# Mamba-2 mixer block followed by a gated mixture-of-experts feed-forward layer

A Trainium2 kernel in raw Bass, and a series of changes to it. Each change is traced through the code, then its result is given.

The first blocks normalise the input and run the mixer over 8 groups and 4 pairs of batches, with `add_proj` summing each group's output projection into `outT`. The second stage transposes `outT` through PSUM for a norm and a residual, computes the routing weights, and sets `outT` back to zero on `gpsimd` once the transposes are counted on `s_tr`. The expert block then runs `hidden_tiles` over 17 hidden tiles of 4 token chunks: `tensor` multiplies, `scalar` and `gpsimd` split values into high and low parts, and `vector` adds each projection from PSUM banks 6 and 7 into `outT`. A last block transposes `outT`, normalises it, adds the residual and stores the result. Each engine follows its own instruction list, and semaphore counts order the engines against each other.

## The inputs

The reference program's inputs, by name, type and shape:

~~~text
L0_attn_hidden_states: float32 [8, 256, 256]
L0_attn_in_proj_w: float32 [10304, 256]
L0_attn_conv_w: float32 [6144, 4]
L0_attn_conv_b: float32 [6144]
L0_attn_dt_bias: float32 [64]
L0_attn_A_log: float32 [64]
L0_attn_D: float32 [64]
L0_attn_norm_w: float32 [4096]
L0_attn_out_proj_w: float32 [256, 4096]
L0_ffn_gate_w: float32 [8, 256]
L0_ffn_expert_fc1: float32 [8, 176, 256]
L0_ffn_expert_fc2: float32 [8, 176, 256]
L0_ffn_expert_proj: float32 [8, 256, 176]
L0_ffn_shared_fc1: float32 [704, 256]
L0_ffn_shared_fc2: float32 [704, 256]
L0_ffn_shared_proj: float32 [256, 704]
L0_ffn_shared_gate_w: float32 [1, 256]
~~~

## The kernel

This version passes the check below. Parts that the changes do not touch are left out, as marked.

~~~python
import concourse.bass as bass
from concourse import mybir
from contextlib import ExitStack
def mamba_moe_sandwich_kernel(nc, x_d, wx_d, wz_d, wo_d, par_d, wdt_d, dtb_d, alog_d,
                              wf_d, wg_d, sq_const_d, mask_d, tie_d, neg_hot_d, f_hot_d, out_d):
    fp32, f32r, bf16 = mybir.dt.float32, mybir.dt.float32r, mybir.dt.bfloat16
    ALU = mybir.AluOpType
    ACT = mybir.ActivationFunctionType
    AX = mybir.AxisListType
    NBATCH, SEQ, HID = 8, 256, 256
    TOK = NBATCH * SEQ
    TILES = TOK // 128
    KH = HID // 128
    GROUPS, HPG, P = 8, 8, 64
    HEADS = GROUPS * HPG
    CT = HPG * P // 128
    CONVT = CT + 2
    TAPS = 4
    PAIRS = NBATCH // 2
    UT = 2 * SEQ
    PARTS = 3
    LROWS = PARTS * HPG
    DROWS = LROWS + PARTS
    INTER = HEADS * P
    E, ROUTES = 8, 9
    FT = 17
    CROWS = PARTS * ROUTES
    CHUNKS = TOK // UT
    EPS = 1e-5
    NPAR = CONVT * TAPS + CONVT + CT + CT
    PA = CONVT * TAPS + CONVT
    ZBANK = (1, 0, 1, 0)
    BLK = 3
    outer = ExitStack()
    with outer:
        def sem(name):
            return outer.enter_context(nc.semaphore(name))
        def need(eng, s, value):
            if isinstance(value, int) and value <= 0:
                return
            eng.wait_ge(s, value)
        cs_parts = nc.dram_tensor("cs_parts", (GROUPS, LROWS, NBATCH * BLK * 128), bf16, kind="Internal").ap()
        def make_sb(stack):
            return lambda name, shape, dt: stack.enter_context(nc.sbuf_tensor(name, shape, dt))
        sb = make_sb(outer)
        PS = outer.enter_context(nc.psum_tensor("PS", [128, 8, 512], fp32))
# ... lines 47 to 64 left out
        L = sb("L", [DROWS, 2, BLK * 128], bf16)
        R = sb("R", [DROWS, 2, HPG, 256], bf16)
# ... lines 67 to 110 left out
        QT = TILES // 4
        with nc.Block() as block:
            @block.sync
            def _(sp):
                for i in range(4):
                    sp.dma_start(x_v[:, QT * i:QT * i + QT, :], xd_v[:, QT * i:QT * i + QT, :]).then_inc(s_x0[i], 16)
                for dst, src in ((ident, sq_const_d[:, 0:128]), (umask, sq_const_d[:, 128:256]),
                                 (sufmask, sq_const_d[:, 256:384]), (mask, mask_d), (dtb, dtb_d),
                                 (alog, alog_d), (neg_hot, neg_hot_d)):
                    sp.dma_start(dst[:, :], src).then_inc(s_c0, 16)
                sp.dma_start(wdt_raw[:, :, :], wdt_d.rearrange("p (k n) -> p k n", k=KH)).then_inc(s_c0, 16)
                sp.dma_start(praw[:, :], par_d[0, :, :]).then_inc(s_par, 16)
                sp.dma_start(wraw[:, :], wx_d[0, :, :]).then_inc(s_raw, 16)
                sp.wait_ge(s_p, PARTS)
                for i in range(PARTS):
                    for g in range(GROUPS):
                        sp.dma_start(cs_parts[g, HPG * i:HPG * i + HPG, :],
                                     csp[i][HPG * g:HPG * g + HPG, :]).then_inc(s_scr, 16)
                sp.wait_ge(s_scr, 16 * PARTS * GROUPS)
            @block.gpsimd
            def _(pool):
                pool.memset(epsc[:, :], EPS).then_inc(s_ms, 1)
                pool.memset(ssq[:, :], 0.0).then_inc(s_ms, 1)
                pool.memset(L[:, :, :], 1.0).then_inc(s_ms, 1)
                pool.wait_ge(s_xn, 4)
                pool.memset(outT[:, :, :], 0.0).then_inc(s_ms, 1)
            @block.vector
            def _(dve):
# ... lines 139 to 170 left out
                dve.tensor_tensor(v[:, :].rearrange("p (t h) -> p t h", h=HEADS),
                                  PS[:, 0:2, :].rearrange("p b (t h) -> p (b t) h", h=HEADS),
                                  dtb[:, :].unsqueeze(1).to_broadcast([128, TILES, HEADS]), ALU.add).then_inc(s_v, 1)
                dve.wait_ge(s_a, 2)
                dve.tensor_scalar(w[:, :], e[:, :], 1.0, None, ALU.add).then_inc(s_v, 1)
                dve.wait_ge(s_v, 2)
                dve.scalar_tensor_tensor(r[:, :], w[:, :], -1.0, e[:, :], ALU.add, ALU.subtract).then_inc(s_v, 1)
                dve.reciprocal(q[:, :], w[:, :]).then_inc(s_v, 1)
                dve.wait_ge(s_v, 4)
                dve.tensor_tensor(q[:, :], r[:, :], q[:, :], ALU.mult).then_inc(s_v, 1)
                dve.wait_ge(s_a, 3)
                dve.wait_ge(s_v, 5)
                dve.tensor_tensor(lnw[:, :], lnw[:, :], q[:, :], ALU.subtract).then_inc(s_v, 1)
                dve.wait_ge(s_v, 6)
                dt_flat = dt_sb[:, :, :, :].rearrange("p t g h -> p (t g h)")
                dve.scalar_tensor_tensor(dt_flat, v[:, :], 0.0, lnw[:, :], ALU.max, ALU.add).then_inc(s_v, 1)
                dve.wait_ge(s_v, 7)
                dve.wait_ge(s_a, 4)
                dve.scalar_tensor_tensor(r[:, :].rearrange("p (t h) -> p t h", h=HEADS),
                                         dt_flat.rearrange("p (t h) -> p t h", h=HEADS), -1.0,
                                         expA[:, :].unsqueeze(1).to_broadcast([128, TILES, HEADS]),
                                         ALU.mult, ALU.mult).then_inc(s_v, 1)
                psum = PS[0:HEADS, :, 0:BLK * 128]
                for i in range(PARTS - 1):
# ... lines 195 to 202 left out
            def _(act):
                act.wait_ge(s_ms, 1)
                for i in range(4):
                    act.wait_ge(s_stat, 2 * i + 2)
                    act.activation(std[:, QT * i:QT * i + QT], mv[:, QT * i:QT * i + QT, 1], ACT.Sqrt,
                                   bias=epsc[:, 0:1]).then_inc(s_sqrt, 1)
                act.wait_ge(s_c0, 16 * 8)
                act.activation(wdt_hi[:, :, :], wdt_raw[:, :, :], ACT.Copy).then_inc(s_wdt, 1)
                for n in range(4 * KH):
                    i, k = n // KH, n % KH
                    act.wait_ge(s_xt, n + 1)
                    act.activation(xnT_hi[:, k, 512 * i:512 * i + 512], PS[:, n, :], ACT.Copy).then_inc(s_hi0, 1)
                v, e, w, lnw, r, q = dtw
                act.wait_ge(s_v, 1)
                act.activation(e[:, :], v[:, :], ACT.Abs).then_inc(s_a, 1)
                act.wait_ge(s_a, 1)
                act.activation(e[:, :], e[:, :], ACT.Exp, scale=-1.0).then_inc(s_a, 1)
                act.wait_ge(s_v, 2)
                act.activation(lnw[:, :], w[:, :], ACT.Ln).then_inc(s_a, 1)
                act.activation(expA[:, :], alog[:, :], ACT.Exp).then_inc(s_a, 1)
                act.wait_ge(s_cs, 1)
                act.activation(csp[0][:, :].rearrange("p (b n) -> p b n", b=NBATCH),
                               PS[0:HEADS, :, 0:BLK * 128], ACT.Copy).then_inc(s_p, 1)
                for i in range(1, PARTS):
                    act.wait_ge(s_r, i)
                    act.activation(csp[i][:, :], csr[i - 1][:, :], ACT.Copy).then_inc(s_p, 1)
            @block.tensor
            def _(pe):
                pe.wait_ge(s_c0, 16 * 8)
                for i in range(4):
                    pe.wait_ge(s_xn, i + 1)
                    for k in range(KH):
                        for t in range(QT):
                            mm = pe.transpose(PS[:, KH * i + k, 128 * t:128 * t + 128],
                                              xn[:, QT * i + t, 128 * k:128 * k + 128], ident[:, :])
                        mm.then_inc(s_xt, 1)
                pe.wait_ge(s_wdt, 2)
                pe.wait_ge(s_lo0, 4 * KH)
                for t in range(TILES):
                    n = 0
                    for lhs, rhs in ((xnT_hi, wdt_hi), (xnT_hi, wdt_lo), (xnT_lo, wdt_hi)):
                        for k in range(KH):
                            mm = pe.matmul(PS[:, t // 8, HEADS * (t % 8):HEADS * (t % 8) + HEADS],
                                           lhs[:, k, 128 * t:128 * t + 128], rhs[:, k, :],
                                           start=(n == 0), stop=(n == 3 * KH - 1))
                            n += 1
                mm.then_inc(s_dtp, 1)
                pe.wait_ge(s_v, 8)
                dA = dtw[4]
                for b in range(NBATCH):
                    for blk, (c, m) in enumerate(((0, umask), (0, sufmask), (1, umask))):
                        t = 2 * b + c
                        mm = pe.matmul(PS[0:HEADS, b, 128 * blk:128 * blk + 128],
                                       dA[:, HEADS * t:HEADS * t + HEADS], m[:, :], start=True, stop=True)
                mm.then_inc(s_cs, 1)
# ... lines 258 to 262 left out
        BC = sb("BC", [128, 2, 2, UT], fp32)
        acc = sb("acc", [128, 3, UT], fp32)
        xdt = sb("xdt", [128, 2, 2, HPG, P], fp32)
        M = sb("M", [128, 2, BLK, HPG, 128], fp32)
# ... lines 267 to 286 left out
        PT = PS[:, 4, :]
        PY = PS[:, 5, :].rearrange("p (c t) -> p c t", c=2)
        PD = PS[:, 2:4, :]
# ... lines 290 to 294 left out
        with nc.Block() as block:
            @block.sync
            def _(sp):
                def load_lr(g, q, b, bt):
                    need(sp, d_done, BLK * (bt - 2) + BLK)
                    n = 2 * q + b
                    src = cs_parts[g, :, BLK * 128 * n:BLK * 128 * n + BLK * 128]
                    sp.dma_start(L[0:LROWS, b, :], src).then_inc(l_in[b], 16)
                    rows = src.rearrange("(p h) t -> p h t", h=HPG)
                    for c in range(2):
                        sp.dma_start(R[LROWS:DROWS, b, :, 128 * c:128 * c + 128],
                                     rows[:, :, 256 * c:256 * c + 128]).then_inc(r_in[b], 16)
                load_lr(0, 0, 0, 0)
                load_lr(0, 0, 1, 1)
                sp.wait_ge(wx_lo_done, CONVT)
                sp.dma_start(wraw[:, 0:KH * CT * 128], wz_d[0, :, :]).then_inc(s_raw, 16)
                sp.wait_ge(wz_lo_done, CT)
                sp.dma_start(wraw[:, 0:CT * HID], wo_d[0, :, :]).then_inc(s_raw, 16)
                def body(g, last):
                    for q in range(PAIRS):
                        u = PAIRS * g + q
                        for b in range(2):
                            if not (last and q == PAIRS - 1):
                                nq = (q + 1) % PAIRS
                                load_lr(g + 1 if q == PAIRS - 1 else g, nq, b, 2 * u + b + 2)
                            if last:
                                continue
                            if q == 1 and b == 0:
                                sp.wait_ge(wo_lo_done, CT * (g + 1))
                                sp.wait_ge(pd_done, g + 1)
                                sp.dma_start(praw[:, :], par_d[g + 1, :, :]).then_inc(s_par, 16)
                                sp.dma_start(wraw[:, :], wx_d[g + 1, :, :]).then_inc(s_raw, 16)
                            if q == 3 and b == 0:
                                sp.wait_ge(wx_lo_done, CONVT * (g + 2))
                                sp.dma_start(wraw[:, 0:KH * CT * 128], wz_d[g + 1, :, :]).then_inc(s_raw, 16)
                            if q == 3 and b == 1:
                                sp.wait_ge(wz_lo_done, CT * (g + 2))
                                sp.dma_start(wraw[:, 0:CT * HID], wo_d[g + 1, :, :]).then_inc(s_raw, 16)
                groups(sp, body)
            @block.tensor
            def _(pe):
# ... lines 336 to 351 left out
                def c_by_b(u, up, b, bt):
# ... lines 353 to 357 left out
                    pe.matmul(PT[:, 256:384], BC[:, up, 0, t + 128:t + 256], BC[:, up, 1, t + 128:t + 256],
                              start=True, stop=True).then_inc(cb_done, 1)
                def decay(u, b, bt, blk):
                    if blk == 0:
                        pe.wait_ge(l_in[b], 16 * (u + 1))
# ... lines 363 to 369 left out
                def turn_x(u, up, b, bt, c):
# ... lines 371 to 378 left out
                    mm.then_inc(t_done, 1)
                def y_t(par, bt, half):
                    if half == 0:
                        pe.wait_ge(m_done, BLK * bt + BLK)
                        pe.wait_ge(xdt_done, 2 * bt + 2)
                    need(pe, y_done, 2 * bt + half)
# ... lines 385 to 464 left out
            def _(act):
# ... lines 466 to 482 left out
                def z_silu(u, ct):
                    act.wait_ge(z_done, CT * u + ct + 1)
                    need(act, gy_done, 4 * u - 1 + ct // 2)
                    act.activation(sz[:, ct, :], PS[:, ZBANK[ct], :], ACT.Silu).then_inc(zs_done, 1)
                def decay_exp(bt, blk):
                    n = BLK * bt + blk
                    act.wait_ge(d_done, n + 1)
                    act.activation(PD, PD, ACT.Relu, scale=-1.0).then_inc(clamp_done, 1)
                    act.wait_ge(clamp_done, n + 1)
                    act.activation(PD, PD, ACT.Exp, scale=-1.0).then_inc(exp_done, 1)
                def square(bt, half):
                    n = 2 * bt + half
# ... lines 495 to 533 left out
                def body(g, last):
                    for q in range(PAIRS):
# ... lines 536 to 576 left out
                        decay_exp(bt, 1)
                        if q == 2 and not last:
                            for k in range(3):
                                split_x(g + 1, k)
# ... lines 581 to 587 left out
                        if ahead:
                            for k in range(3, CONVT):
                                conv_silu(vp, v, k)
                        if q == 3 and not last:
                            for ct in range(CT):
                                split_z(g + 1, ct)
                groups(act, body)
                end = 2 * PAIRS * GROUPS
                for half in range(2):
                    square(end - 1, half)
                    gated_hi(PAIRS * GROUPS - 1, 1, end - 1, half)
            @block.vector
            def _(dve):
                def mask_cb(bt):
                    dve.wait_ge(cb_done, bt + 1)
                    need(dve, m_done, BLK * bt)
                    dve.tensor_tensor(cbm[:, :], PT[:, 0:BLK * 128], mask[:, :], ALU.mult).then_inc(cbm_done, 1)
                def conv(g, v, k):
                    n = CONVT * v + k
                    dve.wait_ge(t0_done, n + 1)
                    dve.wait_ge(pa_done, g + 1)
                    src = PS[:, k % 2, :].rearrange("p (b t) -> p b t", b=2)
                    dst = acc[:, k % 3, :].rearrange("p (b t) -> p b t", b=2)
                    for i, s in enumerate(range(1, TAPS)):
                        if i:
                            dve.wait_ge(tap_link, 2 * n + i)
                        dve.scalar_tensor_tensor(dst[:, :, s:SEQ], src[:, :, 0:SEQ - s],
                                                 par_a[:, TAPS * k + TAPS - 1 - s:TAPS * k + TAPS - s],
                                                 dst[:, :, s:SEQ], ALU.mult, ALU.add)\
                           .then_inc(conv_done if s == TAPS - 1 else tap_link, 1)
                def decay_cb(par, bt, blk):
                    if blk == 0:
                        dve.wait_ge(cbm_done, bt + 1)
                    dve.wait_ge(exp_done, BLK * bt + blk + 1)
                    need(dve, yt_done, 2 * bt - 2)
                    dve.tensor_tensor(M[:, par, blk, :, :], PD.rearrange("p b (h i) -> p (b h) i", i=128),
                                      cbm[:, 128 * blk:128 * blk + 128].unsqueeze(1).to_broadcast([128, HPG, 128]),
                                      ALU.mult).then_inc(m_done, 1)
                def add_skip(g, up, b, bt, half):
                    n = 2 * bt + half
                    dve.wait_ge(yt_done, n + 1)
                    dve.wait_ge(pd_done, g + 1)
                    need(dve, sq_done, n - 1)
                    need(dve, gy_done, n - 1)
                    for cc in range(2):
                        ct = 2 * half + cc
                        ins = dve.scalar_tensor_tensor(y[:, half, cc, :], xT[:, up, ct, SEQ * b:SEQ * b + SEQ],
                                                       par_d_sb[:, ct:ct + 1], PY[:, cc, :], ALU.mult, ALU.add)
                    ins.then_inc(y_done, 1)
                def scale_x(g, q, par, b, bt, c):
                    dve.wait_ge(t_done, 2 * bt + c + 1)
                    need(dve, yt_done, 2 * bt - 2)
                    t = 4 * q + 2 * b + c
                    dve.tensor_tensor(xdt[:, par, c, :, :], PT.rearrange("p (h e) -> p h e", h=HPG),
                                      dt_sb[:, t, g, :].unsqueeze(2).to_broadcast([128, HPG, P]),
                                      ALU.mult).then_inc(xdt_done, 1)
                def add_proj(q, u):
                    dve.wait_ge(o_done, u + 1)
                    for m in range(KH):
                        o = outT[:, m, UT * q:UT * q + UT]
                        ins = dve.tensor_tensor(o, PS[:, 6 + m, :], o, ALU.add)
                    ins.then_inc(oacc_done, 1)
                def conv_params(g):
# ... lines 651 to 661 left out
                def body(g, last):
                    for q in range(PAIRS):
                        u = PAIRS * g + q
                        first = isinstance(u, int) and u == 0
                        ahead = not (last and q == PAIRS - 1)
                        gv, v = (g + 1 if q == PAIRS - 1 else g), u + 1
                        up = q % 2
                        gy_, upy = (g if q else g - 1), 1 - up
                        bt = 2 * u
                        if q == PAIRS - 1 and ahead:
# ... lines 672 to 713 left out
            def _(pool):
                def gate(u, q, b, bt):
                    for half in range(2):
# ... lines 717 to 723 left out
                        pool.tensor_tensor(gy[:, half, :, :], y[:, half, :, :], sz[:, cts, ts],
                                           ALU.mult).then_inc(gy_done, 1)
                        pool.wait_ge(sq_done, n + 1)
                        tok = ssq[:, UT * q + SEQ * b:UT * q + SEQ * b + SEQ]
                        for cc in range(2):
                            need(pool, ssq_link, 2 * n + cc)
                            pool.tensor_tensor(tok, tok, y2[:, half, cc, :], ALU.add).then_inc(ssq_link, 1)
                        pool.wait_ge(hi_done, n + 1)
                        pool.tensor_tensor(g_lo[:, cts, ts], gy[:, half, :, :], g_hi[:, cts, ts].bitcast(fp32),
# ... lines 733 to 752 left out
                def body(g, last):
                    for q in range(PAIRS):
                        u = PAIRS * g + q
                        if not (isinstance(u, int) and u == 0):
                            gate(u - 1, (q - 1) % PAIRS, 1, 2 * u - 1)
                        if q == 1:
                            split_o(g)
                        if q == 3 and not last:
                            for k in range(3, CONVT):
                                split_x(g + 1, k)
                        if q == 2 and not last:
                            for k in range(3):
                                split_x(g + 1, k)
                        gate(u, q, 0, 2 * u)
                        if q == 3 and not last:
                            for ct in range(CT):
                                split_z(g + 1, ct)
# ... lines 770 to 791 left out
        wg_lo = sb("wg_lo", [128, KH, ROUTES + 1], f32r)
        tie = sb("tie", [128, E * E], fp32)
        hot_raw = sb("hot_raw", [CROWS, FT * 128], fp32)
        ident_b = sb("ident_b", [128, 128], bf16)
        lg = sb("lg", [128, TILES, ROUTES + 1], fp32)
        mx = sb("mx", [128, TILES], fp32)
        pr = sb("pr", [128, TILES, E], fp32)
        sm = sb("sm", [128, TILES], fp32)
        gts = sb("gts", [128, TILES, E, E], fp32)
        eqs = sb("eqs", [128, TILES, E, E], fp32)
        rank = sb("rank", [128, TILES, E], fp32)
        comb = sb("comb", [128, TILES, ROUTES], fp32)
        comb_r = sb("comb_r", [128, TILES, ROUTES], fp32)
        cparts = sb("cparts", [128, TILES, PARTS, ROUTES], bf16)
        def tile_ps(t):
            return PS[:, t // 2, HID * (t % 2):HID * (t % 2) + HID]
        s_in = sem("s2_in")
        s_f = [sem(f"moe_weights_in{i}") for i in range(2)]
        s_on, s_idb, s_var, s_rn = sem("s2_ones"), sem("s2_ident_bf16"), sem("s2_var_psum"), sem("s2_std")
        s_tr, s_d, s_ac = sem("s2_outT_turned"), sem("s2_dve"), sem("s2_act")
        s_xo, s_x1 = sem("s2_scaled"), sem("s2_residual")
        s_st, s_sq, s_n = sem("s2_stat"), sem("s2_sqrt"), sem("s2_normed")
        s_t2, s_h2, s_l2 = sem("s2_xT"), sem("s2_hi"), sem("s2_lo")
        s_g, s_lg, s_e, s_ct, s_cc = sem("s2_gate_w"), sem("s2_logits"), sem("s2_exp"), sem("s2_combT"), sem("s2_combT_copy")
        s_q, s_cp = sem("s2_route_dve"), sem("s2_route_parts")
        s_xn2, s_rs2 = sem("s2_norm_squared"), sem("s2_rstd")
        with nc.Block() as block:
            @block.sync
            def _(sp):
                for dst, src in ((x1[:, :, :], xd_v), (wg_raw[:, :, :], wg_d.rearrange("p (k n) -> p k n", k=KH)),
                                 (tie[:, :], tie_d), (hot_raw[:, :], f_hot_d)):
                    sp.dma_start(dst, src).then_inc(s_in, 16)
                for f in range(2):
                    sp.dma_start(wf_raw[:, f, :], wf_d[f, :, :]).then_inc(s_f[f], 16)
            @block.gpsimd
            def _(pool):
                pool.memset(ones[:, :], 1.0).then_inc(s_on, 1)
                pool.wait_ge(s_tr, TILES // 2)
                pool.memset(outT[:, :, :], 0.0)
            @block.tensor
            def _(pe):
                pe.wait_ge(s_on, 1)
                for t in range(TILES):
                    mm = pe.matmul(PS[:, 7, t:t + 1], ssq[:, 128 * t:128 * t + 128], ones[:, :], start=True, stop=True)
                mm.then_inc(s_var, 1)
                for t in range(TILES):
                    if t == 14:
                        pe.wait_ge(s_rn, 1)
                    for k in range(KH):
                        mm = pe.transpose(PS[:, t // 2, HID * (t % 2) + 128 * k:HID * (t % 2) + 128 * k + 128],
                                          outT[:, k, 128 * t:128 * t + 128], ident[:, :])
                    if t % 2:
                        mm.then_inc(s_tr, 1)
                pe.wait_ge(s_xo, TILES)
                for i in range(4):
                    pe.wait_ge(s_n, i + 1)
                    for k in range(KH):
                        for t in range(QT):
                            mm = pe.transpose(PS[:, KH * i + k, 128 * t:128 * t + 128],
                                              xo[:, QT * i + t, 128 * k:128 * k + 128], ident[:, :])
                        mm.then_inc(s_t2, 1)
                pe.wait_ge(s_g, 2)
                pe.wait_ge(s_l2, 4 * KH)
                for t in range(TILES):
                    n = 0
                    for lhs, rhs in ((xnT_hi, wg_hi), (xnT_hi, wg_lo), (xnT_lo, wg_hi)):
                        for k in range(KH):
                            mm = pe.matmul(PS[:, 0, (ROUTES + 1) * t:(ROUTES + 1) * (t + 1)],
                                           lhs[:, k, 128 * t:128 * t + 128], rhs[:, k, :],
                                           start=(n == 0), stop=(n == 3 * KH - 1))
                            n += 1
                mm.then_inc(s_lg, 1)
                pe.wait_ge(s_cp, PARTS)
                pe.wait_ge(s_idb, 1)
                cps = PS[0:CROWS, 1:3, :].bitcast(bf16).rearrange("p b t -> p (b t)")
                for t in range(TILES):
                    mm = pe.transpose(cps[:, 128 * t:128 * t + 128],
                                      cparts[:, t, :, :].rearrange("p a r -> p (a r)"), ident_b[:, :])
                mm.then_inc(s_ct, 1)
            @block.scalar
            def _(act):
                act.wait_ge(s_var, 1)
                act.activation(std[:, :], PS[:, 7, 0:TILES], ACT.Sqrt, scale=1.0 / INTER, bias=epsc[:, 0:1]).then_inc(s_rn, 1)
                act.wait_ge(s_d, 3)
                act.activation(std[:, :], v2[:, :], ACT.Sqrt, bias=epsc[:, 0:1]).then_inc(s_ac, 1)
                act.wait_ge(s_d, 6)
                for t in range(TILES):
                    act.activation(xo[:, t, :], tile_ps(t), ACT.Identity, scale=scl[:, t:t + 1],
                                   bias=shf[:, t:t + 1]).then_inc(s_xo, 1)
                for i in range(4):
                    act.wait_ge(s_st, 2 * i + 2)
                    act.activation(std[:, QT * i:QT * i + QT], mv[:, QT * i:QT * i + QT, 1], ACT.Sqrt,
                                   bias=epsc[:, 0:1]).then_inc(s_sq, 1)
                act.wait_ge(s_in, 16 * 4)
                act.activation(wg_hi[:, :, :], wg_raw[:, :, :], ACT.Copy).then_inc(s_g, 1)
                for n in range(4 * KH):
                    i, k = n // KH, n % KH
                    act.wait_ge(s_t2, n + 1)
                    act.activation(xnT_hi[:, k, 512 * i:512 * i + 512], PS[:, n, :], ACT.Copy).then_inc(s_h2, 1)
                act.wait_ge(s_q, 3)
                act.activation(pr[:, :, :], pr[:, :, :], ACT.Exp).then_inc(s_e, 1)
                act.activation(sm[:, :], lg[:, :, E], ACT.Exp, scale=-1.0).then_inc(s_e, 1)
            @block.vector
            def _(dve):
                dve.tensor_copy(ident_b[:, :], ident[:, :]).then_inc(s_idb, 1)
                dve.wait_ge(s_rn, 1)
                dve.reciprocal(rn[:, :], std[:, :]).then_inc(s_d, 1)
                for i in range(TILES // 2):
                    dve.wait_ge(s_tr, i + 1)
                    for t in (2 * i, 2 * i + 1):
                        ins = dve.bn_stats(st[:, t, :], tile_ps(t))
                ins.then_inc(s_d, 1)
                dve.wait_ge(s_d, 2)
                for t in range(TILES):
                    ins = dve.bn_aggr(mv[:, t, :], st[:, t, :])
                dve.tensor_tensor(v2[:, :], rn[:, :], rn[:, :], ALU.mult).then_inc(s_xn2, 1)
                dve.wait_ge(s_xn2, 1)
                dve.tensor_tensor(v2[:, :], v2[:, :], mv[:, :, 1], ALU.mult).then_inc(s_d, 1)
                dve.wait_ge(s_ac, 1)
                dve.reciprocal(rstd[:, :], std[:, :]).then_inc(s_d, 1)
                dve.wait_ge(s_d, 4)
                dve.tensor_tensor(scl[:, :], rstd[:, :], rn[:, :], ALU.mult).then_inc(s_d, 1)
                dve.wait_ge(s_d, 5)
                dve.scalar_tensor_tensor(shf[:, :], mv[:, :, 0], -1.0, scl[:, :], ALU.mult, ALU.mult).then_inc(s_d, 1)
                dve.wait_ge(s_in, 16 * 4)
                for i in range(4):
                    a, b = QT * i, QT * i + QT
                    dve.wait_ge(s_xo, b)
                    dve.tensor_tensor(x1[:, a:b, :], x1[:, a:b, :], xo[:, a:b, :], ALU.add).then_inc(s_x1, 1)
                    dve.wait_ge(s_x1, i + 1)
                    for t in range(a, b):
# ... lines 923 to 928 left out
                for i in range(4):
# ... lines 930 to 933 left out
                    for t in range(a, b):
                        ins = dve.tensor_scalar(xo[:, t, :], x1[:, t, :], mv[:, t, 0:1], rstd[:, t:t + 1],
                                                ALU.subtract, ALU.mult)
                    ins.then_inc(s_n, 1)
                dve.wait_ge(s_g, 1)
# ... lines 939 to 954 left out
                dve.wait_ge(s_e, 1)
                dve.tensor_reduce(mx[:, :], pr[:, :, :], AX.X, ALU.add).then_inc(s_q, 1)
                dve.wait_ge(s_e, 2)
                dve.tensor_scalar(sm[:, :], sm[:, :], 1.0, None, ALU.add).then_inc(s_q, 1)
                dve.wait_ge(s_q, 5)
                dve.reciprocal(mx[:, :], mx[:, :]).then_inc(s_q, 1)
                dve.reciprocal(comb[:, :, E], sm[:, :]).then_inc(s_q, 1)
                dve.wait_ge(s_q, 7)
                dve.tensor_tensor(pr[:, :, :], pr[:, :, :], mx[:, :].unsqueeze(2).to_broadcast([128, TILES, E]),
                                  ALU.mult).then_inc(s_q, 1)
                dve.wait_ge(s_q, 8)
                full = [128, TILES, E, E]
# ... lines 967 to 971 left out
                dve.wait_ge(s_q, 10)
                dve.tensor_tensor(eqs[:, :, :, :], eqs[:, :, :, :], before, ALU.mult).then_inc(s_q, 1)
                dve.wait_ge(s_q, 11)
                dve.tensor_tensor(gts[:, :, :, :], gts[:, :, :, :], eqs[:, :, :, :], ALU.add).then_inc(s_q, 1)
                dve.wait_ge(s_q, 12)
                dve.tensor_reduce(rank[:, :, :], gts[:, :, :, :], AX.X, ALU.add).then_inc(s_q, 1)
                dve.wait_ge(s_q, 13)
                dve.scalar_tensor_tensor(comb[:, :, 0:E], rank[:, :, :], 2.0, pr[:, :, :], ALU.is_lt,
                                         ALU.mult).then_inc(s_q, 1)
                dve.wait_ge(s_q, 14)
                src = comb
# ... lines 983 to 1005 left out
        def hidden_tiles(eng, body):
            body(0, 0, 0, False)
            with eng.Fori(0, (FT - 3) // 2) as i:
                body(2 * i + 1, i, 1, False)
                body(2 * i + 2, i + 1, 0, False)
            body(FT - 2, (FT - 2) // 2, 1, False)
            body(FT - 1, (FT - 1) // 2, 0, True)
        with nc.Block() as block:
            @block.sync
            def _(sp):
                def body(f, pair, par, last):
                    if last or (isinstance(f, int) and f == FT - 2):
                        return
                    sp.wait_ge(wfl_done, f + 1)
                    sp.dma_start(wf_raw[:, par, :], wf_d[f + 2, :, :]).then_inc(s_f[par], 16)
                hidden_tiles(sp, body)
            @block.tensor
            def _(pe):
                def hidden(f, par, c, which, bank, s):
                    n = 0
                    for whl, xhl in ((wf_hi, xnT_hi), (wf_hi, xnT_lo), (wf_lo, xnT_hi)):
# ... lines 1027 to 1031 left out
                    if s is not None:
                        mm.then_inc(s, 1)
                def project(j, par, c):
                    pe.wait_ge(hlo_done, j + 1)
                    need(pe, fa_done, j)
# ... lines 1037 to 1041 left out
                    mm.then_inc(p_done, 1)
                def body(f, pair, par, last):
                    pe.wait_ge(wfl_done, f + 1)
                    for c in range(CHUNKS):
                        j = CHUNKS * f + c
                        need(pe, hc_done, j - 1)
                        hidden(f, par, c, 0, c % 2, f1_done)
                        hidden(f, par, c, 1, 2 + c % 2, None)
                        if isinstance(f, int):
                            hot = f_hot[:, 128 * f:128 * f + 128]
                        else:
                            hot = f_hot[:, bass.ds(128 * f, 128)]
                        pe.matmul(PS[:, 4 + c % 2, :], hot, combT[:, UT * c:UT * c + UT],
                                  start=True, stop=True).then_inc(f2_done, 1)
                        if not (isinstance(j, int) and j < 2):
                            project(j - 2, par if c >= 2 else 1 - par, (c - 2) % CHUNKS)
                hidden_tiles(pe, body)
                end = CHUNKS * FT
                project(end - 2, 0, CHUNKS - 2)
                project(end - 1, 0, CHUNKS - 1)
            @block.scalar
            def _(act):
                def split(f, pair, par):
                    act.wait_ge(s_f[par], 16 * (pair + 1))
                    need(act, p_done, CHUNKS * (f - 1))
                    act.activation(wf_hi[:, par, :], wf_raw[:, par, :], ACT.Copy).then_inc(wfh_done, 1)
                split(0, 0, 0)
                def high(j, c):
                    act.wait_ge(hc_done, j + 1)
                    need(act, p_done, j - 3)
                    act.activation(h_hi[:, c, :], hc[:, c % 2, :], ACT.Copy).then_inc(hhi_done, 1)
                def body(f, pair, par, last):
                    for c in range(CHUNKS):
                        j = CHUNKS * f + c
                        act.wait_ge(f1_done, j + 1)
                        need(act, hm_done, j - 1)
                        act.activation(sl[:, c % 2, :], PS[:, c % 2, :], ACT.Silu).then_inc(sl_done, 1)
                        high(j, c)
                        if c == 2 and not last:
                            split(f + 1, pair + par, 1 - par)
                hidden_tiles(act, body)
            @block.vector
            def _(dve):
                def add_up(j, c):
                    dve.wait_ge(p_done, j + 1)
                    o = outT[:, :, UT * c:UT * c + UT]
                    dve.tensor_tensor(o, PS[:, 6:8, :], o, ALU.add).then_inc(fa_done, 1)
                def body(f, pair, par, last):
                    for c in range(CHUNKS):
                        j = CHUNKS * f + c
                        dve.wait_ge(sl_done, j + 1)
                        dve.wait_ge(f2_done, j + 1)
                        dve.tensor_tensor(hm[:, c % 2, :], PS[:, 2 + c % 2, :], sl[:, c % 2, :], ALU.mult).then_inc(hm_done, 1)
                        dve.wait_ge(hm_done, j + 1)
                        need(dve, hlo_done, j - 1)
                        dve.tensor_tensor(hc[:, c % 2, :], PS[:, 4 + c % 2, :], hm[:, c % 2, :], ALU.mult).then_inc(hc_done, 1)
                        if not (isinstance(j, int) and j < 2):
                            add_up(j - 2, (c - 2) % CHUNKS)
                hidden_tiles(dve, body)
                end = CHUNKS * FT
                add_up(end - 2, CHUNKS - 2)
                add_up(end - 1, CHUNKS - 1)
            @block.gpsimd
            def _(pool):
                def split(f, pair, par):
                    pool.wait_ge(wfh_done, f + 1)
                    pool.tensor_tensor(wf_lo[:, par, :], wf_raw[:, par, :], wf_hi[:, par, :].bitcast(fp32),
                                       ALU.subtract).then_inc(wfl_done, 1)
                split(0, 0, 0)
                def body(f, pair, par, last):
                    for c in range(CHUNKS):
                        j = CHUNKS * f + c
                        pool.wait_ge(hhi_done, j + 1)
                        pool.tensor_tensor(h_lo[:, c, :], hc[:, c % 2, :], h_hi[:, c, :].bitcast(fp32),
                                           ALU.subtract).then_inc(hlo_done, 1)
                        if c == 2 and not last:
                            split(f + 1, pair + par, 1 - par)
                hidden_tiles(pool, body)
        s3.close()
        sb = make_sb(outer)
# ... lines 1122 to 1125 left out
        with nc.Block() as block:
            @block.tensor
            def _(pe):
                for t in range(TILES):
                    for k in range(KH):
                        mm = pe.transpose(PS[:, t // 2, HID * (t % 2) + 128 * k:HID * (t % 2) + 128 * k + 128],
                                          outT[:, k, 128 * t:128 * t + 128], ident[:, :])
                    if t % 2:
                        mm.then_inc(s_tr4, 1)
            @block.vector
            def _(dve):
                for i in range(4):
                    a, b = QT * i, QT * i + QT
                    for t in range(a, b):
                        dve.wait_ge(s_tr4, t // 2 + 1)
                        ins = dve.bn_stats(st[:, t, :], tile_ps(t))
                    ins.then_inc(s_d4, 1)
                    dve.wait_ge(s_d4, 4 * i + 1)
                    for t in range(a, b):
                        ins = dve.bn_aggr(mv[:, t, :], st[:, t, :])
                    ins.then_inc(s_d4, 1)
                    dve.wait_ge(s_a4, i + 1)
                    dve.reciprocal(rstd[:, a:b], std[:, a:b]).then_inc(s_d4, 1)
                    dve.wait_ge(s_d4, 4 * i + 3)
                    dve.scalar_tensor_tensor(shf[:, a:b], mv[:, a:b, 0], -1.0, rstd[:, a:b], ALU.mult,
                                             ALU.mult).then_inc(s_d4, 1)
                    dve.wait_ge(s_sc4, b)
                    dve.tensor_tensor(res[:, a:b, :], res[:, a:b, :], x1[:, a:b, :], ALU.add).then_inc(s_o4, 1)
            @block.scalar
            def _(act):
                for i in range(4):
                    a, b = QT * i, QT * i + QT
                    act.wait_ge(s_d4, 4 * i + 2)
                    act.activation(std[:, a:b], mv[:, a:b, 1], ACT.Sqrt, bias=epsc[:, 0:1]).then_inc(s_a4, 1)
                    act.wait_ge(s_d4, 4 * i + 4)
                    for t in range(a, b):
                        act.activation(res[:, t, :], tile_ps(t), ACT.Identity, scale=rstd[:, t:t + 1],
                                       bias=shf[:, t:t + 1]).then_inc(s_sc4, 1)
            @block.sync
            def _(sp):
                for i in range(4):
                    a, b = QT * i, QT * i + QT
                    sp.wait_ge(s_o4, i + 1)
                    sp.dma_start(out_v[:, a:b, :], res[:, a:b, :]).then_inc(s_out, 16)
                sp.wait_ge(s_out, 16 * 4)
def kernel(L0_attn_hidden_states, L0_attn_in_proj_w, L0_attn_conv_w, L0_attn_conv_b, L0_attn_dt_bias,
# ... lines 1172 to 1178 left out
    G, CT, HID, INTER, GN, H = 8, 4, 256, 4096, 1024, 64
    E, F, FS, FT = 8, 176, 704, 17
# ... lines 1181 to 1185 left out
    def by_group(bcx, *rest):
        B, C, X = bcx
        return np.concatenate([v.reshape(G, -1, *rest) for v in (B, C, X)], axis=1)
# ... lines 1189 to 1209 left out
    tie = np.tile(one(np.arange(E)[None, :] < np.arange(E)[:, None]).reshape(1, -1), (128, 1))
    neg_hot = np.concatenate([np.tile(-np.eye(8, dtype=np.float32), (3, 1)), np.zeros((3, 8), np.float32)])
    route = np.concatenate([np.repeat(np.arange(E), F), np.full(FT * 128 - E * F, E)])
    f_hot = np.tile(one(np.arange(E + 1)[:, None] == route[None, :]), (3, 1))
    ins = dict(x=x, wx=k_major(by_group(bcx(np.concatenate([wx, wB, wC])), HID)), wz=k_major(wz.reshape(G, -1, HID)),
               wo=wo, par=par, wdt=k_major(wdt[None])[0], dtb=np.tile(a(L0_attn_dt_bias), (128, 1)),
               alog=np.tile(a(L0_attn_A_log), (128, 1)), wf=wf, wg=k_major(wg[None])[0], squares=squares, mask=mask,
# ... lines 1217 to 1219 left out
    for name, v in ins.items():
        v = np.ascontiguousarray(v)
        arrays[f"in_{name}"] = v
        aps.append(nc.dram_tensor(f"in_{name}", v.shape, mb.dt.from_np(v.dtype), kind="ExternalInput").ap())
    aps.append(nc.dram_tensor("out", x.shape, mb.dt.float32, kind="ExternalOutput").ap())
# ... lines 1225 to 1228 left out
~~~

## The check

Each version is built for the chip and then run in the instruction-level simulator with its race detector on. The run must end, and the outputs must be finite and agree with the reference within bounds. A version can fail by a data race (a PSUM bank conflict among them), a semaphore race, a deadlock, NaN or inf, wrong values, a read of memory that it has not written, or a refusal by the build. The simulator fills memory that was never written with NaN and refuses most reads of bytes that still belong to an earlier tile.

## Change 1, to the kernel above

~~~diff
--- before.py
+++ after.py
@@ -826,8 +826,6 @@
             @block.gpsimd
             def _(pool):
                 pool.memset(ones[:, :], 1.0).then_inc(s_on, 1)
-                pool.wait_ge(s_tr, TILES // 2)
-                pool.memset(outT[:, :, :], 0.0)
             @block.tensor
             def _(pe):
                 pe.wait_ge(s_on, 1)
@@ -1082,10 +1080,13 @@
                 hidden_tiles(act, body)
             @block.vector
             def _(dve):
-                def add_up(j, c):
+                def add_up(j, c, first):
                     dve.wait_ge(p_done, j + 1)
                     o = outT[:, :, UT * c:UT * c + UT]
-                    dve.tensor_tensor(o, PS[:, 6:8, :], o, ALU.add).then_inc(fa_done, 1)
+                    if first:
+                        dve.tensor_copy(o, PS[:, 6:8, :]).then_inc(fa_done, 1)
+                    else:
+                        dve.tensor_tensor(o, PS[:, 6:8, :], o, ALU.add).then_inc(fa_done, 1)
                 def body(f, pair, par, last):
                     for c in range(CHUNKS):
                         j = CHUNKS * f + c
@@ -1096,11 +1097,11 @@
                         need(dve, hlo_done, j - 1)
                         dve.tensor_tensor(hc[:, c % 2, :], PS[:, 4 + c % 2, :], hm[:, c % 2, :], ALU.mult).then_inc(hc_done, 1)
                         if not (isinstance(j, int) and j < 2):
-                            add_up(j - 2, (c - 2) % CHUNKS)
+                            add_up(j - 2, (c - 2) % CHUNKS, isinstance(j, int) and j - 2 < CHUNKS)
                 hidden_tiles(dve, body)
                 end = CHUNKS * FT
-                add_up(end - 2, CHUNKS - 2)
-                add_up(end - 1, CHUNKS - 1)
+                add_up(end - 2, CHUNKS - 2, False)
+                add_up(end - 1, CHUNKS - 1, False)
             @block.gpsimd
             def _(pool):
                 def split(f, pair, par):
~~~

The change drops the second-stage memset of `outT` and its wait, and has `add_up` copy PSUM into `outT` when its new `first` argument is true, adding otherwise. Two things are to be checked: whether every chunk of `outT` has `first` true on its first `add_up` under `hidden_tiles`, and whether the transposes that read the old `outT` finish before the first `tensor_copy` overwrites it.

`CHUNKS` is 2048 // 512 = 4, and `hidden_tiles` opens with `body(0, 0, 0, False)`, where `j` is an int from 0 to 3. The guard skips 0 and 1, so only `j` 2 and 3 call `add_up`, for chunks 0 and 1, with `first` true. The next bodies sit under `eng.Fori(0, (FT - 3) // 2)` with `f` built from the loop value, so `isinstance(j, int)` is false. Their `c` 0 and 1 make the first calls for chunks 2 and 3, and both take the `tensor_tensor` branch. With the memset deleted, they add to the mixer sum that `add_proj` left in `outT`.

`mm.then_inc(s_tr, 1)` fires 8 times, and the DVE's `bn_stats` loop waits for `s_tr` up to 8. The Trainium skill's TensorE page says matmuls complete in program order, so all 32 transposes have read `outT` before that DVE stream reaches a copy.

The overwrite is safe, but columns 1024 to 2047 of `outT` end as mixer projection plus expert sum. The last block normalises that into finite, wrong outputs.

Verdict: it gives wrong values.

Result: the version gave wrong values.

~~~text
output 0 (8, 256, 256): relative error 3.726e-01 (under 2e-2 is asked for); farthest at (5, 106, 26): 8.198325157165527 for 3.343256950378418
~~~

## Change 2, to the kernel above

~~~diff
--- before.py
+++ after.py
@@ -807,7 +807,7 @@
             return PS[:, t // 2, HID * (t % 2):HID * (t % 2) + HID]
         s_in = sem("s2_in")
         s_f = [sem(f"moe_weights_in{i}") for i in range(2)]
-        s_on, s_idb, s_var, s_rn = sem("s2_ones"), sem("s2_ident_bf16"), sem("s2_var_psum"), sem("s2_std")
+        s_on, s_var, s_rn = sem("s2_ones"), sem("s2_var_psum"), sem("s2_std")
         s_tr, s_d, s_ac = sem("s2_outT_turned"), sem("s2_dve"), sem("s2_act")
         s_xo, s_x1 = sem("s2_scaled"), sem("s2_residual")
         s_st, s_sq, s_n = sem("s2_stat"), sem("s2_sqrt"), sem("s2_normed")
@@ -862,7 +862,7 @@
                             n += 1
                 mm.then_inc(s_lg, 1)
                 pe.wait_ge(s_cp, PARTS)
-                pe.wait_ge(s_idb, 1)
+                pe.wait_ge(s_on, 2)
                 cps = PS[0:CROWS, 1:3, :].bitcast(bf16).rearrange("p b t -> p (b t)")
                 for t in range(TILES):
                     mm = pe.transpose(cps[:, 128 * t:128 * t + 128],
@@ -893,7 +893,7 @@
                 act.activation(sm[:, :], lg[:, :, E], ACT.Exp, scale=-1.0).then_inc(s_e, 1)
             @block.vector
             def _(dve):
-                dve.tensor_copy(ident_b[:, :], ident[:, :]).then_inc(s_idb, 1)
+                dve.tensor_copy(ident_b[:, :], ident[:, :]).then_inc(s_on, 1)
                 dve.wait_ge(s_rn, 1)
                 dve.reciprocal(rn[:, :], std[:, :]).then_inc(s_d, 1)
                 for i in range(TILES // 2):
@@ -1082,10 +1082,13 @@
                 hidden_tiles(act, body)
             @block.vector
             def _(dve):
-                def add_up(j, c):
+                def add_up(j, c, first):
                     dve.wait_ge(p_done, j + 1)
                     o = outT[:, :, UT * c:UT * c + UT]
-                    dve.tensor_tensor(o, PS[:, 6:8, :], o, ALU.add).then_inc(fa_done, 1)
+                    if first:
+                        dve.tensor_copy(o, PS[:, 6:8, :]).then_inc(fa_done, 1)
+                    else:
+                        dve.tensor_tensor(o, PS[:, 6:8, :], o, ALU.add).then_inc(fa_done, 1)
                 def body(f, pair, par, last):
                     for c in range(CHUNKS):
                         j = CHUNKS * f + c
@@ -1096,11 +1099,11 @@
                         need(dve, hlo_done, j - 1)
                         dve.tensor_tensor(hc[:, c % 2, :], PS[:, 4 + c % 2, :], hm[:, c % 2, :], ALU.mult).then_inc(hc_done, 1)
                         if not (isinstance(j, int) and j < 2):
-                            add_up(j - 2, (c - 2) % CHUNKS)
+                            add_up(j - 2, (c - 2) % CHUNKS, isinstance(j, int) and j - 2 < CHUNKS)
                 hidden_tiles(dve, body)
                 end = CHUNKS * FT
-                add_up(end - 2, CHUNKS - 2)
-                add_up(end - 1, CHUNKS - 1)
+                add_up(end - 2, CHUNKS - 2, False)
+                add_up(end - 1, CHUNKS - 1, False)
             @block.gpsimd
             def _(pool):
                 def split(f, pair, par):
~~~

The change has `add_up` copy rather than add when `first` is true, and replaces `s_idb` with a second increment of `s_on`. Two things are to be checked: whether `pe.wait_ge(s_on, 1)` guarantees that the memset of `ones` has landed, and whether every chunk of `outT` whose first `add_up` has `first` false holds zeros by then.

Two engines now raise `s_on`: Pool with `pool.memset(ones[:, :], 1.0).then_inc(s_on, 1)`, and the DVE with `dve.tensor_copy(ident_b[:, :], ident[:, :]).then_inc(s_on, 1)`. Each line stands first in its engine's function of that block, with no wait in front of it, and the engines run independently. The first increment to land brings `s_on` to 1, whichever engine made it.

`pe.wait_ge(s_on, 1)` is therefore met by the DVE copy alone. PE then starts its 16 matmuls of `ssq` with `ones` while the memset may still be under way, and those sums feed the `Sqrt` behind `s_var`. The later `pe.wait_ge(s_on, 2)` needs both increments and is sound; the wait for 1 is the one that does not name its producer.

In `outT`, chunks 0 and 1 are copied at `j` 2 and 3. Chunks 2 and 3 first add inside `Fori`, onto the zeros of the memset that is kept after `pool.wait_ge(s_tr, TILES // 2)`. That part holds; the version fails by a semaphore race on `s_on`, which can harm a chip too.

Verdict: it fails with a semaphore race.

Result: the version failed with a semaphore race.

~~~text
SemaphoreRace: PE (I-7882) waits for semaphore $163 s2_ones >= 1, which can be met by Pool (I-7876) (incremented it to 1) and also by DVE (I-8138) (incremented it to 2): on hardware the wait may pass after either.
~~~

## Change 3, to the kernel above

~~~diff
--- before.py
+++ after.py
@@ -807,7 +807,7 @@
             return PS[:, t // 2, HID * (t % 2):HID * (t % 2) + HID]
         s_in = sem("s2_in")
         s_f = [sem(f"moe_weights_in{i}") for i in range(2)]
-        s_on, s_idb, s_var, s_rn = sem("s2_ones"), sem("s2_ident_bf16"), sem("s2_var_psum"), sem("s2_std")
+        s_on, s_var, s_rn = sem("s2_ones"), sem("s2_var_psum"), sem("s2_std")
         s_tr, s_d, s_ac = sem("s2_outT_turned"), sem("s2_dve"), sem("s2_act")
         s_xo, s_x1 = sem("s2_scaled"), sem("s2_residual")
         s_st, s_sq, s_n = sem("s2_stat"), sem("s2_sqrt"), sem("s2_normed")
@@ -826,8 +826,6 @@
             @block.gpsimd
             def _(pool):
                 pool.memset(ones[:, :], 1.0).then_inc(s_on, 1)
-                pool.wait_ge(s_tr, TILES // 2)
-                pool.memset(outT[:, :, :], 0.0)
             @block.tensor
             def _(pe):
                 pe.wait_ge(s_on, 1)
@@ -862,7 +860,7 @@
                             n += 1
                 mm.then_inc(s_lg, 1)
                 pe.wait_ge(s_cp, PARTS)
-                pe.wait_ge(s_idb, 1)
+                pe.wait_ge(s_on, 2)
                 cps = PS[0:CROWS, 1:3, :].bitcast(bf16).rearrange("p b t -> p (b t)")
                 for t in range(TILES):
                     mm = pe.transpose(cps[:, 128 * t:128 * t + 128],
@@ -893,7 +891,7 @@
                 act.activation(sm[:, :], lg[:, :, E], ACT.Exp, scale=-1.0).then_inc(s_e, 1)
             @block.vector
             def _(dve):
-                dve.tensor_copy(ident_b[:, :], ident[:, :]).then_inc(s_idb, 1)
+                dve.tensor_copy(ident_b[:, :], ident[:, :]).then_inc(s_on, 1)
                 dve.wait_ge(s_rn, 1)
                 dve.reciprocal(rn[:, :], std[:, :]).then_inc(s_d, 1)
                 for i in range(TILES // 2):
@@ -1082,10 +1080,13 @@
                 hidden_tiles(act, body)
             @block.vector
             def _(dve):
-                def add_up(j, c):
+                def add_up(j, c, first):
                     dve.wait_ge(p_done, j + 1)
                     o = outT[:, :, UT * c:UT * c + UT]
-                    dve.tensor_tensor(o, PS[:, 6:8, :], o, ALU.add).then_inc(fa_done, 1)
+                    if first:
+                        dve.tensor_copy(o, PS[:, 6:8, :]).then_inc(fa_done, 1)
+                    else:
+                        dve.tensor_tensor(o, PS[:, 6:8, :], o, ALU.add).then_inc(fa_done, 1)
                 def body(f, pair, par, last):
                     for c in range(CHUNKS):
                         j = CHUNKS * f + c
@@ -1096,11 +1097,11 @@
                         need(dve, hlo_done, j - 1)
                         dve.tensor_tensor(hc[:, c % 2, :], PS[:, 4 + c % 2, :], hm[:, c % 2, :], ALU.mult).then_inc(hc_done, 1)
                         if not (isinstance(j, int) and j < 2):
-                            add_up(j - 2, (c - 2) % CHUNKS)
+                            add_up(j - 2, (c - 2) % CHUNKS, isinstance(j, int) and j - 2 < CHUNKS)
                 hidden_tiles(dve, body)
                 end = CHUNKS * FT
-                add_up(end - 2, CHUNKS - 2)
-                add_up(end - 1, CHUNKS - 1)
+                add_up(end - 2, CHUNKS - 2, False)
+                add_up(end - 1, CHUNKS - 1, False)
             @block.gpsimd
             def _(pool):
                 def split(f, pair, par):
~~~

The change removes the second-stage memset of `outT`, makes `add_up` copy when `first` is true, and counts the `ident_b` copy on `s_on` in place of `s_idb`. Two things are to be checked: whether every chunk of `outT` has `first` true on its first `add_up`, and whether `pe.wait_ge(s_on, 1)` guarantees that the memset of `ones` has landed.

In `body(0, 0, 0, False)` the integer `j` runs 0 to 3, and `add_up` is called at 2 and 3, copying into chunks 0 and 1. Chunks 2 and 3 get their first call at `c` 0 and 1 of the first body under `eng.Fori`, where `j` is no int and `first` is false. With the memset gone they add to the mixer sum from `add_proj`, so half of `outT` would be wrong. That fault lies in the expert block and shows only in the outputs.

The second stage runs earlier. There `s_on` is raised once by Pool's memset of `ones` and once by the DVE's `tensor_copy` into `ident_b`. Both are the first instruction of their engine's function in that block, with no wait ahead of them, so either can land first.

If the copy does, `s_on` stands at 1 and `pe.wait_ge(s_on, 1)` passes. PE then multiplies `ssq` by `ones` before the memset is known to have landed. The wait cannot tell its two producers apart: a semaphore race, met at PE's first wait of the stage, ahead of every `add_up`.

Verdict: it fails with a semaphore race.

Result: the version failed with a semaphore race.

~~~text
SemaphoreRace: PE (I-7880) waits for semaphore $163 s2_ones >= 1, which can be met by Pool (I-7876) (incremented it to 1) and also by DVE (I-8136) (incremented it to 2): on hardware the wait may pass after either.
~~~

## Change 4, to the kernel above

~~~diff
--- before.py
+++ after.py
@@ -1082,10 +1082,13 @@
                 hidden_tiles(act, body)
             @block.vector
             def _(dve):
-                def add_up(j, c):
+                def add_up(j, c, first):
                     dve.wait_ge(p_done, j + 1)
                     o = outT[:, :, UT * c:UT * c + UT]
-                    dve.tensor_tensor(o, PS[:, 6:8, :], o, ALU.add).then_inc(fa_done, 1)
+                    if first:
+                        dve.tensor_copy(o, PS[:, 6:8, :]).then_inc(fa_done, 1)
+                    else:
+                        dve.tensor_tensor(o, PS[:, 6:8, :], o, ALU.add).then_inc(fa_done, 1)
                 def body(f, pair, par, last):
                     for c in range(CHUNKS):
                         j = CHUNKS * f + c
@@ -1096,11 +1099,11 @@
                         need(dve, hlo_done, j - 1)
                         dve.tensor_tensor(hc[:, c % 2, :], PS[:, 4 + c % 2, :], hm[:, c % 2, :], ALU.mult).then_inc(hc_done, 1)
                         if not (isinstance(j, int) and j < 2):
-                            add_up(j - 2, (c - 2) % CHUNKS)
+                            add_up(j - 2, (c - 2) % CHUNKS, isinstance(j, int) and j - 2 < CHUNKS)
                 hidden_tiles(dve, body)
                 end = CHUNKS * FT
-                add_up(end - 2, CHUNKS - 2)
-                add_up(end - 1, CHUNKS - 1)
+                add_up(end - 2, CHUNKS - 2, False)
+                add_up(end - 1, CHUNKS - 1, False)
             @block.gpsimd
             def _(pool):
                 def split(f, pair, par):
~~~

The change gives `add_up` a `first` argument under which it copies PSUM into `outT` instead of adding, and keeps the second-stage memset of `outT`. Two things are to be checked: whether `gpsimd`'s memset of `outT` completes before any `add_up` touches it, and whether each chunk of `outT` starts from a copy or from zeros, and is copied into at most once.

Pool waits `pool.wait_ge(s_tr, TILES // 2)`, which is 8; PE raises `s_tr` on the 8 odd tiles, so the transposes have read `outT` before the memset. The memset itself carries no increment. Later on the same queue Pool writes `h_lo` and raises `hlo_done`. The Trainium skill's GPSIMD page says each Q7 core starts an instruction after finishing its share of the previous one, and an instruction completes when all eight cores have. So `hlo_done` at 1 means the memset has landed. `project` waits for it and raises `p_done`, and `add_up` waits for `p_done`.

The integer `j` of 2 and 3 in the first body copies into chunks 0 and 1. Chunks 2 and 3 are first reached inside `Fori`, where `isinstance(j, int)` is false, and add onto zeros. The bodies for `f` 15 and 16 have `j - 2` from 58 to 65, not below 4, and the last two calls pass `False`. Each chunk thus receives 17 projections from a clean start. Both branches raise `fa_done` once, so `need(pe, fa_done, j)` still guards banks 6 and 7.

Verdict: it passes the check.

Result: the version passed the check.
